# A change to a kernel

A Trainium2 kernel in raw Bass. Each change is traced through the code before it is run; then its result is given, and at the end why.

## The inputs

From the reference program:

~~~python
kernel_name = 'mk_gps_d2_gnn_r8_c6ac77'
~~~

The reference program's inputs, by name, type and shape:

~~~text
x: float32 [1250, 1024]
src: int32 [20000]
dst: int32 [20000]
edge_weight: float32 [20000]
L0_gnn_qmask: float32 [50, 60, 2]
L0_gnn_W1: float32 [1024, 512]
L0_gnn_b1: float32 [512]
L0_gnn_gate_w: float32 [4, 1024, 1]
L0_gnn_gate_b: float32 [4, 1]
L0_mix_Wq: float32 [1024, 1024]
L0_mix_bq: float32 [1024]
L0_mix_Wk: float32 [1024, 1024]
L0_mix_bk: float32 [1024]
L0_mix_Wv: float32 [1024, 1024]
L0_mix_bv: float32 [1024]
L0_mix_Wo: float32 [1024, 1024]
L0_mix_bo: float32 [1024]
L0_ffn_gate: float32 [1024, 8]
L0_ffn_experts_w1: float32 [8, 1024, 512]
L0_ffn_experts_w2: float32 [8, 512, 1024]
L0_ffn_experts_w3: float32 [8, 1024, 512]
L1_gnn_bias: float32 [1024]
L1_mix_q_w: float32 [1024, 1024]
L1_mix_q_b: float32 [1024]
L1_mix_k_w: float32 [1024, 1024]
L1_mix_k_b: float32 [1024]
L1_mix_v_w: float32 [1024, 1024]
L1_mix_v_b: float32 [1024]
L1_mix_o_w: float32 [1024, 1024]
L1_mix_o_b: float32 [1024]
L1_ffn_w_gate: int32 [384, 1024]
L1_ffn_w_up: int32 [384, 1024]
L1_ffn_w_down: int32 [1024, 384]
~~~

## The kernel

This version passes the check below. Parts that the changes do not touch are left out, as marked.

~~~python
from contextlib import contextmanager, ExitStack
import math
import numpy as np
import concourse.bass as bass
from concourse import mybir
F32, F32R, I32, U32, U16, BF16 = (mybir.dt.float32, mybir.dt.float32r, mybir.dt.int32, mybir.dt.uint32,
                                  mybir.dt.uint16, mybir.dt.bfloat16)
ALU = mybir.AluOpType
ACT = mybir.ActivationFunctionType
AX = mybir.AxisListType
P = 128
N = 1250
E = 20000
D = 1024
NH = 512
# ... lines 16 to 19 left out
TM = N
PITCH = -(-N // P) * P
TC = 10
# ... lines 23 to 27 left out
WB = -(-D // TP)
# ... lines 29 to 36 left out
class Signal:
    def __init__(self, sem, order, each):
        self.sem = sem
# ... lines 40 to 43 left out
    def last(self):
        return self.sem, max(self.value.values())
# ... lines 46 to 58 left out
class Phase:
    spent = []
    def __init__(self, nc, tag, wall=True):
        self.nc, self.tag, self.wall, self.ctx, self.sems = nc, tag, wall, ExitStack(), []
    def __enter__(self):
        return self
    def __exit__(self, *a):
        self.ctx.close()
        if a[0] is None:
            self.spent += self.sems
            if self.wall:
                self.nc.all_engine_barrier()
                self.nc.clear_and_free_semaphores(self.spent)
                self.nc.all_engine_barrier()
                self.spent.clear()
    def sem(self, n):
        self.sems.append(self.nc.alloc_semaphore(f"{self.tag}_{n}"))
        return self.sems[-1]
    def raises(self, n, order, each=1):
        return Signal(self.sem(n), order, each)
    def hand_on(self, *signals):
        self.sems = [t for t in self.sems if t not in [g.sem for g in signals]]
        return signals
    def take(self, *signals):
        self.sems += [g.sem for g in signals]
        return signals
    def sb(self, n, shape, d=F32):
        return self.ctx.enter_context(self.nc.sbuf_tensor(f"{self.tag}_{n}", shape, d))
    def banks(self, count):
        return [self.ctx.enter_context(self.nc.psum_tensor(f"{self.tag}_bank{i}", [P, 512], F32))
                for i in range(count)]
    def block(self):
        return Stream(self.nc)
    def branches(self):
        return self.ctx.enter_context(self.nc.Block())
class Room:
    def __init__(self, t):
        self.t, self.used = t.rearrange("p a b -> p (a b)"), 0
    def take(self, shape, dtype):
        size = math.prod(shape[1:]) * (1 if dtype == BF16 else 2)
        t = self.t[0:shape[0], self.used:self.used + size].bitcast(dtype)
        self.used += size
        assert self.used <= self.t.shape[1]
        names = "abc"[:len(shape) - 1]
        dims = {n: k for n, k in zip(names[1:], shape[2:])}
        return t.rearrange(f"p ({' '.join(names)}) -> p {' '.join(names)}", **dims) if dims else t
class Ahead:
    def __init__(self, p, raw, units, name="ahead"):
        self.raw, self.units = raw, units
        self.loaded = [p.raises(f"{name}{s}", [u], 16) for s, u in enumerate(units)]
    def load(self, e, w_dram, s):
        e.dma_start(self.raw[:, s], w_dram[self.units[s]]).then_inc(self.loaded[s].sem, 16)
class Weights:
    def __init__(self, raw, kept, scale=None):
        self.raw, self.hi, self.lo, self.scale = raw, kept[:, 0], kept[:, 1], scale
# ... lines 114 to 125 left out
        self.raw, self.hi, self.lo = raw[:, 0], *place
# ... lines 127 to 134 left out
    (wh, wl), (xh, xl) = w, x
# ... lines 136 to 147 left out
def parts(xh, xl, t, count=KC):
# ... lines 149 to 154 left out
def tokens(c):
    return slice(c * P, c * P + rows_of(c))
# ... lines 157 to 163 left out
class Norm:
# ... lines 165 to 170 left out
    def at(self, t, c):
        return t[0:self.rows(c), c % self.depth:c % self.depth + 1]
    def moments_of(self, e, x, c):
# ... lines 174 to 181 left out
        e.reciprocal(self.at(self.rv, c), self.at(self.ve, c)).then_inc(self.inverse.sem)
    def root(self, e, c):
        e.wait_ge(*self.inverse[c])
        e.activation(self.at(self.y, c), self.at(self.rv, c), ACT.Sqrt).then_inc(self.rooted.sem)
# ... lines 186 to 195 left out
class Resident:
    signals = {}
    def __init__(self, p, units, width, raw, slots, ahead, kept, made=0, more=None, lent=()):
# ... lines 199 to 206 left out
        self.slots, self.raw = slots, raw
        self.loaded = {u: a.loaded[s][u] for a in (ahead, more) if a for s, u in enumerate(a.units)}
# ... lines 209 to 215 left out
    def load(self, e, w_dram, u):
# ... lines 217 to 219 left out
        e.dma_start(self.raw[:, s], w_dram[u]).then_inc(self.signals[s].sem, 16)
    def make_high(self, e, u):
        s = u % self.slots
        e.wait_ge(*self.loaded[u])
# ... lines 224 to 229 left out
    (xh, xl), (wh, wl) = x, w
# ... lines 231 to 234 left out
def sort_and_embed(nc, xh, xl, x_dram, w_dram, bias_dram, x1, res, dram, idx, pay, spill, raw, then, xa, kept, ps, room, place, lent, xb):
    RING, PB, HR, LR, QC, TR, SHIFT = 4, 12, 3, 4, 16, 4, 17
    NB = 102
    NP = -(-NB // PB)
    OVER = -(-2 ** SHIFT // TP)
    GROUPS_AT, SUMS_AT = range(0, 5), range(1, 6)
# ... lines 241 to 247 stand in the diff
        x_in = [p.raises(f"x_in{b}", range(b, TC, RING), 16) for b in range(RING)]
        x_out = [p.raises(f"x_out{b}", range(b, TC, RING), 16) for b in range(RING)]
        x1_out = [p.raises(f"x1_out{b}", range(b, TC, 2), 16) for b in range(2)]
        ld, consts = p.raises("ld", ["bias"], 16), p.raises("consts", ["one", "ident"])
        normed, turned, high, low = (p.raises(n_, C) for n_ in ("normed", "turned", "high", "low"))
        done, evicted, summed = (p.raises(n_, C) for n_ in ("done", "evicted", "summed"))
# ... lines 254 to 256 left out
        last = lambda i: (i, wide(i) // 3 - 1)
# ... lines 258 to 267 left out
        beyond, spread, based, shown, found, offset = (p.raises(n_, [n_]) for n_ in (
            "beyond", "spread", "based", "shown", "found", "offset"))
        hot_turned, gathered = p.raises("hot_turned", QS), p.raises("gathered", QS)
        first = Ahead(p, raw.rearrange("p s (h n) -> p (s h) n", n=NH), U, "first")
# ... lines 272 to 277 stand in the diff
        src, dst, wgt = sb("src", [EP, EK], I32), sb("dst", [EP, EK], I32), sb("wgt", [EP, EK])
        hs, hd = sb("hs", [EP, EK], I32), sb("hd", [EP, EK], I32)
        fs, fd, fhs, fhd = sb("fs", [EP, EK]), sb("fd", [EP, EK]), sb("fhs", [EP, EK]), sb("fhd", [EP, EK])
# ... lines 281 to 283 left out
        hot = room.take([EP, HR, PB, EK], BF16)
# ... lines 285 to 287 left out
        rank, cnt, incl = room.take([EP, EK], F32), room.take([NBUCK, EK], BF16), sb("incl", [NBUCK, EK])
# ... lines 289 to 295 left out
        bk = room.take([P, 2], F32)
        sbi = sb("sbi", [P, 2], I32)
        bkb, far, sbf, offc, offw = (room.take([P, 2], F32) for _ in range(5))
        off = sb("off", [P, 2, 2], I32)
        pos, ob, over, posi, lo7, hi7, idf, hif = fs, fd, wgt, src, hs, hd, fhs, fhd
        px = [two_banks(ps, 2 * b).rearrange("p (k n) -> p k n", n=P) for b in range(2)]
        py, pg = [ps[:, 4 + b] for b in range(2)], two_banks(ps, 6)
# ... lines 303 to 309 left out
        def _(e):
            def load(c):
                if c >= RING:
                    e.wait_ge(*x_out[c % RING][c - RING])
                e.dma_start(slot(c)[0:rows_of(c)], x_dram[tokens(c)]).then_inc(x_in[c % RING].sem, 16)
# ... lines 315 to 334 left out
            for c in C:
# ... lines 336 to 354 left out
                e.dma_start(x1[tokens(c)], x1_of(c)[0:r]).then_inc(x1_out[c % 2].sem, 16)
                e.wait_ge(*summed[c])
                e.dma_start(res[tokens(c)], slot(c)[0:r]).then_inc(x_out[c % RING].sem, 16)
                for i in (2 * c, 2 * c + 1):
                    if i < NP:
                        e.wait_ge(*local[last(i)])
# ... lines 361 to 368 left out
            for c in range(TC - RING, TC - 2):
                e.wait_ge(*x_out[c % RING][c])
            e.wait_ge(*offs["offs"])
            e.wait_ge(*fill.last())
# ... lines 373 to 389 left out
        def _(e):
# ... lines 391 to 430 left out
            for c in C:
# ... lines 432 to 435 left out
                for k in U:
                    if c == 0:
                        e.wait_ge(*w.low[k])
                    y = times(e, [(py[b][0:r], slice(0, NH))], (xh[:, k, tokens(c)], xl[:, k, tokens(c)]),
# ... lines 440 to 445 stand in the diff
                        m = KC * (c - 1) + 2 * (k - KC // 2)
                        for m in range(m, min(m + 2, len(groups))):
                            add(m)
# ... lines 449 to 467 left out
            query.begin(e, ps, xh, xl).then_inc(begun.sem)
        @block.scalar
        def _(e):
            def split(c):
                r = rows_of(c)
                e.wait_ge(*turned[c])
                e.activation(xh[:, :, tokens(c)], px[c % 2][:, :, 0:r], ACT.Copy).then_inc(high.sem)
            def take(m):
                i, j = groups[m]
                e.wait_ge(*ranked[i, j])
                if j == 0 and i >= LR:
                    e.wait_ge(*piece_summed[i - LR])
                    e.wait_ge(*cnt_out[i % LR][i - LR])
                e.activation(flat(loc(i)[:, 3 * j:3 * j + 3]), pg[0:EP + 1, 0:3 * EK], ACT.Copy).then_inc(local.sem)
# ... lines 482 to 502 left out
            e.wait_ge(*ahead.loaded[0][2])
            query.make_hi(e).then_inc(q_high.sem)
        @block.vector
        def _(e):
# ... lines 507 to 528 left out
            def pick(i):
                e.wait_ge(*local[last(i)])
# ... lines 531 to 565 left out
            for c in C:
# ... lines 567 to 629 left out
                if c == 9:
# ... lines 631 to 650 left out
                    e.scalar_tensor_tensor(idx[:], idf[:], float(NCH), hif[:], ALU.mult, ALU.add)
                    e.wait_ge(*q_high["q"])
                    query.make_lo(e).then_inc(q_low.sem)
                e.wait_ge(*done[c])
                if c >= 2:
                    e.wait_ge(*x1_out[b][c - 2])
                if c == TC - 2:
                    e.wait_ge(*x_out[2][6])
# ... lines 659 to 661 left out
                e.tensor_tensor(t, t, x1_of(c)[0:r], ALU.add).then_inc(summed.sem)
# ... lines 663 to 668 left out
                if c == 7:
                    e.scalar_tensor_tensor(key[:], fhd[:], float(TC), fhs[:], ALU.mult, ALU.add)
                    e.scalar_tensor_tensor(pay[:, :, 0], fhs[:], -float(TP), fs[:], ALU.mult, ALU.add)
                    e.scalar_tensor_tensor(pay[:, :, 1], fhd[:], -float(TP), fd[:], ALU.mult, ALU.add)
                    e.tensor_copy(pay[:, :, 2], wgt[:])
# ... lines 674 to 681 stand in the diff
        C, U, HALVES = range(TC), range(KC), [slice(0, D // 2), slice(D // 2, D)]
        n = Norm(p)
        at_in = [p.raises(f"at_in{b}", range(2 - b, TC, 2), 16) for b in range(2)]
        x_in = [p.raises(f"x_in{b}", range(b, TC, 2), 16) for b in range(2)]
        x_out = [p.raises(f"x_out{b}", range(b, TC, 2), 16) for b in range(2)]
        consts = p.raises("consts", ["one", "ident"])
        at_high, at_low = (p.raises(n_, C[1:]) for n_ in ("at_high", "at_low"))
        done, summed = p.raises("done", C), p.raises("summed", C)
        spent, u_high, u_low = (p.raises(n_, range(2)) for n_ in ("spent", "u_high", "u_low"))
        begun = p.raises("begun", ["gate0", "gate1", "up0"])
        normed, turned, high, low = (p.raises(n_, C) for n_ in ("normed", "turned", "high", "low"))
        p.take(*first.loaded, *more.loaded, *at_stored, *base_stored)
        w = Resident(p, KC, D, first.raw, SLOTS, first, kept, MADE, more)
        ahead, up = Ahead(p, raw, range(2)), Weights(raw, kept, then_scale)
        xn = p.sb("xn", [P, D])
        ident = p.sb("ident", [P, P])
        px = [two_banks(ps, 2 * b).rearrange("p (k n) -> p k n", n=P) for b in range(2)]
        py = [two_banks(ps, 4 + 2 * b) for b in range(2)]
        block = p.block()
        @block.sync
        def _(e):
            def load_at(c):
# ... lines 704 to 706 left out
                e.dma_start(ar[:, b, :, 0:r], at[:, :, tokens(c)].rearrange("k p n -> p k n")).then_inc(at_in[b].sem, 16)
            for t in at_stored:
                e.wait_ge(*t.last())
            load_at(1)
            for t in base_stored:
                e.wait_ge(*t.last())
            for c in range(2):
                e.dma_start(xr[0:rows_of(c), c], base[tokens(c)]).then_inc(x_in[c].sem, 16)
            for c in C:
# ... lines 716 to 722 left out
                e.wait_ge(*summed[c])
                e.dma_start(out[tokens(c)], xr[0:r, b]).then_inc(x_out[b].sem, 16)
                if c + 2 < TC:
                    e.wait_ge(*x_out[b][c])
                    e.wait_ge(*normed[c])
                    e.dma_start(xr[0:rows_of(c + 2), b], base[tokens(c + 2)]).then_inc(x_in[b].sem, 16)
# ... lines 729 to 732 left out
        def _(e):
# ... lines 734 to 742 left out
            for c in C:
# ... lines 744 to 746 left out
                if c >= 2:
                    e.wait_ge(*summed[c - 2])
# ... lines 749 to 758 left out
                m.then_inc(done.sem)
            e.wait_ge(*u_low[0])
            e.wait_ge(*summed[TC - 2])
            for t in range(2):
                e.wait_ge(*low[(CUTS[t + 1] - 1) // P])
                product(e, ps[:, 4 + t, 0:width(t)], up.blocks(0, 0, KC), parts(xh, xl, t)).then_inc(begun.sem)
# ... lines 765 to 767 left out
            product(e, ps[:, 0, 0:width(0)], up.blocks(1, 0, KC), parts(xh, xl, 0)).then_inc(begun.sem)
        @block.scalar
        def _(e):
            def split_at(c):
                e.wait_ge(*at_in[c % 2][c])
                e.activation(xh[:, :, tokens(c)], ar[:, c % 2, :, 0:rows_of(c)], ACT.Copy).then_inc(at_high.sem)
            def split(c):
# ... lines 775 to 777 left out
                e.activation(xh[:, :, tokens(c)], px[c % 2][:, :, 0:r], ACT.Copy).then_inc(high.sem)
            for u in range(MADE, KC):
                w.make_high(e, u)
            for c in C:
                if c + 1 < TC:
                    split_at(c + 1)
                else:
                    for s in range(2):
                        e.wait_ge(*spent[s])
                        e.wait_ge(*ahead.loaded[s][s])
# ... lines 788 to 792 left out
        def _(e):
# ... lines 794 to 797 left out
            def evict(c):
# ... lines 799 to 801 left out
                e.wait_ge(*done[c])
                e.tensor_tensor(t, t, py[b][0:r], ALU.add).then_inc(summed.sem)
# ... lines 804 to 828 left out
def project_and_count(nc, tag, at, w_dram, bias_dram, res, dram, c16, first, more, at_stored, xr, halves, ps, ox, ar0):
    SLOTS, MADE, HB, HOT, PAIR = 4, 4, TC // 2, 3, 2
    UN = HB * HOME
    with Phase(nc, tag) as p:
        C, U, HALVES = range(TC), range(KC), [slice(0, D // 2), slice(D // 2, D)]
# ... lines 834 to 840 left out
        x_out = [p.raises(f"x_out{b}", range(b, TC, 3), 16) for b in range(3)]
        s_in, b_in, consts = p.raises("s_in", ["slots"], 16), p.raises("b_in", ["bias"], 16), p.raises("consts", ["iota"])
        at_high, at_low = (p.raises(n_, C[1:]) for n_ in ("at_high", "at_low"))
        based, done, summed = (p.raises(n_, C) for n_ in ("based", "done", "summed"))
# ... lines 845 to 848 left out
        ended, added = p.raises("ended", weighed), p.raises("added", weighed)
        stored = [p.raises(f"stored{b}", range(b, WB, 2), 32) for b in range(2)]
        p.take(*first.loaded, *more.loaded, *at_stored)
        w = Resident(p, KC, D, first.raw, SLOTS, first, halves, MADE, more)
        ar, bias = [ar0, p.sb("ar", [P, KC, P])[:]], p.sb("bias", [P, D])
        other = p.sb("x", [P, 2, KC, P], F32R)
        xh, xl = ([ox[:, h], other[:, h]] for h in range(2))
# ... lines 856 to 862 left out
        py = [two_banks(ps, b) for b in (2, 0)]
# ... lines 864 to 867 left out
        kept = {g: n for n, g in enumerate(weighty)}
# ... lines 869 to 876 left out
        def _(e):
            def load_at(c):
                if c > 2:
                    e.wait_ge(*at_low[c - 2])
                e.dma_start(ar[c % 2][:, :, 0:rows_of(c)], at[:, :, tokens(c)].rearrange("k p n -> p k n")).then_inc(at_in[c % 2].sem, 16)
            def load_x(c):
                if c >= 3:
                    e.wait_ge(*x_out[c % 3][c - 3])
                e.dma_start(xr[0:rows_of(c), c % 3], res[tokens(c)]).then_inc(x_in[c % 3].sem, 16)
            e.dma_start(slots[:], dram["slots"].rearrange("p (c f) -> p c f", f=4)[:, 0:NST]).then_inc(s_in.sem, 16)
            for t in at_stored:
                e.wait_ge(*t.last())
# ... lines 889 to 1011 left out
        def _(e):
# ... lines 1013 to 1038 left out
            def add(sub):
                i, h, f = sub
                if sub in wth:
                    nb = blocks(*sub, WB)
                    e.wait_ge(*ended[sub])
                    if (h, f) == (0, 0) and i >= 2:
                        e.wait_ge(*stored[i % 2][i - 2])
                    o = wacc[0:TP, i % 2, (h * HB + f) * TP:(h * HB + f + nb) * TP].rearrange("p (d n) -> p d n", n=TP)
                    e.tensor_reduce(o, cell(wth[sub] % 2)[:, 0:nb].rearrange("p d a n -> p d n a"), AX.X,
                                    ALU.add).then_inc(added.sem)
# ... lines 1049 to 1052 left out
            def evict(c):
                t = xr[0:rows_of(c), c % 3]
                e.wait_ge(*based[c])
                e.wait_ge(*done[c])
                e.tensor_tensor(t, t, py[c % 2][0:rows_of(c)], ALU.add).then_inc(summed.sem)
# ... lines 1058 to 1088 left out
def scatter(e, p, dram, idx, pay, first, last):
# ... lines 1090 to 1093 left out
    e.wait_ge(*scat[last - 1])
def graph_overflow(nc, dram, c16, spill):
# ... lines 1096 to 1098 left out
    with Phase(nc, "gb") as p:
# ... lines 1100 to 1102 left out
        source, target, scaled, done, added = ([p.sem(f"{n}{h}") for h in range(2)]
# ... lines 1104 to 1160 left out
        def _(e):
            with some(e):
                for h in range(2):
                    e.sem_inc(done[h], 1)
                with e.Fori(0, TURNS) as i:
                    for h in range(2):
# ... lines 1167 to 1175 left out
                        m.then_inc(done[h])
        @block.vector
        def _(e):
            with some(e):
                for h in range(2):
                    e.sem_inc(added[h], 1)
# ... lines 1182 to 1192 left out
                with e.Fori(0, TURNS) as i:
                    for h in range(2):
                        turn(e, done[h], i + 1)
                        hot(i, h)
                    for h in range(2):
                        turn(e, done[h], i + 2)
# ... lines 1199 to 1204 left out
                            i_ = e.tensor_tensor(b, b, pw[2 * h + u // 4][0:TP, u % 4, 0:TP], ALU.add)
                            if u < UN - 1:
                                e.drain()
# ... lines 1208 to 1220 stand in the diff
        for j in J[1:]:
            a, b = 2 * j, 2 * j + 1
            made += [(a, K), (a, V), (b, K), (a, Q), (b, V), (b, Q)]
# ... lines 1224 to 1231 left out
        loaded = [p.raises(f"loaded{s}", line[SLOTS + s::SLOTS], 16) for s in range(SLOTS)]
        arrived = lambda u: first.loaded[nth[u]][u[0] * 3 + u[1]] if nth[u] < SLOTS else loaded[nth[u] % SLOTS][u]
# ... lines 1234 to 1241 left out
        stored = [p.raises(f"stored{t}", range(PAIRS), 16) for t in T]
        kv_mapped = kv_map if softly else kv_raw
        own = lambda n, shape: room.take(shape, F32) if room else p.sb(n, shape)[:]
# ... lines 1245 to 1257 left out
        ar, oh, ol, out_bank = onto
# ... lines 1259 to 1261 left out
        ahead, more = Ahead(p, raw, MADE), Ahead(p, raw, range(4, KC), "more")
# ... lines 1263 to 1273 left out
        def kv_slot(u):
            return 2 * (u[0] % 2) + u[1]
# ... lines 1276 to 1278 left out
        def _(e):
            def load(u):
                n = nth[u]
                if n > SLOTS:
                    e.wait_ge(*low[line[n - SLOTS]])
                e.dma_start(raw[:, n % SLOTS], w_dram[u[0] * 3 + u[1]]).then_inc(loaded[n % SLOTS].sem, 16)
            def load_bias(j):
                e.dma_start(bkv[:], bkv_dram[j:j + 1].broadcast_to([P, 2 * W2])).then_inc(bld.sem, 16)
            def store(q, t):
                e.wait_ge(*at_out[q, t])
                e.dma_start(at[q, :, tile(t)], ats[:, tile(t)]).then_inc(stored[t].sem, 16)
            load((1, V))
            e.dma_start(bq[:], bq_dram, allow_slow_non_contiguous=True).then_inc(ld.sem, 16)
# ... lines 1292 to 1306 left out
            for s in MADE:
                e.wait_ge(*low[line[len(line) - SLOTS + s]])
                ahead.load(e, then, s)
            e.wait_ge(*stored[0][A - 1])
            e.dma_start(ar[:, part], at[part, :, tokens(0)].rearrange("k p n -> p k n")).then_inc(pairs_in.sem, 16)
            for s in MADE:
                e.wait_ge(*o_low[s])
                more.load(e, then, s)
            store(A, 0)
            store(A, 1)
            store(B, 0)
            store(A, 2)
            store(B, 1)
# ... lines 1320 to 1325 stand in the diff
                i.then_inc(consts.sem)
                e.wait_ge(*consts["mask", a])
            e.memset(mf[:], 0.0)
            e.memset(kv[:, 0, :, :, W2:KW].bitcast(F32), 1.0)
            e.memset(kv[:, 1, :, :, W2:KW].bitcast(F32), 0.0).then_inc(consts.sem)
            if beside:
                beside(e, p)
        @block.tensor
        def _(e):
            def query(q, t):
# ... lines 1336 to 1342 left out
                for k in range(KC):
                    e.matmul(o, place[0][:, cut(k)], xl[:, k, tile(t)], start=k == 0, stop=False)
                for k in range(KC):
                    e.matmul(o, place[0][:, cut(k)], xh[:, k, tile(t)], start=False, stop=False)
# ... lines 1347 to 1437 left out
        def _(e):
            def hi(u):
                e.wait_ge(*arrived(u))
                if u[1] == Q:
# ... lines 1442 to 1447 stand in the diff
                e.wait_ge(*(q_done[q, t] if q or t else begun["q"]))
                if q:
                    e.wait_ge(*q_low[q - 1, t])
                if softly:
# ... lines 1452 to 1454 left out
                if softly:
                    e.activation(n, n, ACT.Exp, scale=-1.0).then_inc(q_exp.sem)
            def ask_high(q, t):
                if softly:
# ... lines 1459 to 1462 left out
            def den(q, t):
                if softly:
# ... lines 1465 to 1486 left out
            def out_hi(s):
                e.wait_ge(*ahead.loaded[s][s])
                e.wait_ge(*kv_done[J[-1], TC - 1])
                out.make_hi(e, s).then_inc(o_high.sem)
            def pairs_high():
                e.wait_ge(*pairs_in["pairs"])
                e.wait_ge(*q_done[B, 2])
                e.activation(oh[:, part], ar[:, part], ACT.Copy).then_inc(at_high.sem)
# ... lines 1495 to 1504 left out
            for t in xr_free if softly else ():
                e.wait_ge(*t.last())
# ... lines 1507 to 1561 left out
        def _(e):
            def lo(u):
                e.wait_ge(*high[u])
                e.tensor_tensor(held(1, u), raw[:, nth[u] % SLOTS], held(0, u).bitcast(F32), ALU.subtract).then_inc(low.sem)
            def answer(q, t):
# ... lines 1567 to 1572 left out
            def evict(q, t):
# ... lines 1574 to 1580 left out
                if q:
                    e.wait_ge(*stored[t][q - 1])
# ... lines 1583 to 1625 left out
            def pairs_low():
                e.wait_ge(*at_high["pairs"])
                e.tensor_tensor(ol[:, part], ar[:, part], oh[:, part].bitcast(F32), ALU.subtract).then_inc(at_low.sem)
# ... lines 1629 to 1633 left out
            for t in xr_free:
                e.wait_ge(*t.last())
# ... lines 1636 to 1699 left out
EX = 8
TOP = 2
NTILE = (TOP * N + EX * (P - 1)) // P
SEATS = (TC + 1) * P
SPARE = NTILE - (TOP * N + P - 1) // P
HID = 512
HC = HID // P
UNITS = KC + HC
FIRST = 4
def graph_layer(nc, tag, g, cnt, dram, zero, seats, res, res_stored, rows, xn, gate_dram, gate, logits, given):
    HOPS, HALF, RING, LATE, JOINT = 4, TC // 2, 4, 2, 3
    HWID = (HALF * TP, HALF * TP)
    K, T = range(HOPS), range(TC)
    ABW = -(-HALF * TP // 4) * 2
    with Phase(nc, tag) as p:
# ... lines 1715 to 1732 left out
        EARLY = T[:HALF]
        norm = Norm(p, EARLY, node_rows, HALF)
        x_in = [p.raises(f"x_in{c}", [c], 32) for c in T]
        added, scaled, x_out = p.raises("added", EARLY), p.raises("scaled", EARLY), [p.raises(f"x_out{c}", [c], 32) for c in EARLY]
# ... lines 1737 to 1763 left out
                e.dma_start(g[:, c], dram["x1"][c * TP:c * TP + P]).then_inc(x1_first.sem, 16)
# ... lines 1765 to 1768 left out
                e.dma_start(g[:, c], dram["x1"][c * TP:c * TP + P]).then_inc(x1s.sem, 16)
            move(e, g[:, TC - 1], dram["x1"][nodes(TC - 1)], x1_last.sem)
# ... lines 1771 to 1890 left out
        def _(e):
# ... lines 1892 to 1894 left out
            def copy_row(h, name):
                e.wait_ge(*ab_done[name])
                for n, b in enumerate(AB[h]):
                    at, w = h * HALF * TP + n * ABW, min(ABW, HALF * TP - n * ABW)
# ... lines 1899 to 1948 left out
        def _(e):
# ... lines 1950 to 2080 left out
            def last(d):
                e.wait_ge(*ended[d])
                update(1, [d])
# ... lines 2084 to 2097 left out
def route(nc, tag, g, res, gate, logits, seats, seat, answer, share, plan, rows, early, x_in, w_dram, exraw, given, blank):
    with Phase(nc, tag) as p:
        C, U, H, M = range(TC), range(KC), TC - len(x_in), logits.shape[1]
        p.take(*x_in)
        n = Norm(p, C[H:], node_rows)
        x_out = [p.raises(f"x_out{c}", [c], 32) for c in C[H:]]
        added, normed = (p.raises(n_, C[H:]) for n_ in ("added", "normed"))
        turned, copied = (p.raises(n_, C[M:]) for n_ in ("turned", "copied"))
        PAIRS = range(TC // 2)
# ... lines 2107 to 2110 left out
        summed, totals = p.raises("summed", PAIRS), p.raises("totals", ["all"])
# ... lines 2112 to 2114 left out
        at, af = p.sb("at", [TP, TC, EX], U32), p.sb("af", [TP, TC, EX])
        df, ex, sums = (p.sb(n_, [TP, TC]) for n_ in ("df", "ex", "sums"))
        hot, picked = p.sb("hot", [TP, TOP, TC, EX]), p.sb("picked", [TP, TOP, TC, EX])
        sel, place = p.sb("sel", [TP, TC, EX], BF16), p.sb("place", [TP, TC, EX])
        io, step, before, tri, ones, ident = (given[n_] for n_ in ("io", "step", "before", "tri", "ones", "ident"))
        first, shift = p.sb("first", [TP, EX]), p.sb("shift", [TP, EX])
# ... lines 2121 to 2334 left out
def experts(nc, tag, seats, served, w_dram, plan, raw, units_in, xr, xr_free, raw_, then):
    RING = 6
    STEPS = range(NTILE + 1)
    with Phase(nc, tag) as p:
        T = range(NTILE)
# ... lines 2340 to 2342 left out
        loaded = [p.raises(f"loaded{u}", T, 16) for u in range(UNITS)]
# ... lines 2344 to 2347 left out
        ahead = Ahead(p, raw_, range(4))
# ... lines 2349 to 2355 left out
        xh, xl = p.sb("xh", [P, 2, KC, P], F32R), p.sb("xl", [P, 2, KC, P], F32R)
# ... lines 2357 to 2362 left out
        py = p.ctx.enter_context(nc.psum_tensor(f"{tag}_py", [P, 2, HID], F32))
# ... lines 2364 to 2367 left out
        def _(e):
            units, news = {}, {}
            def load_x(i):
# ... lines 2371 to 2373 left out
                e.dma_start(xr[:, i % 2], seats[bass.ds(start, P)]).then_inc(x_in[i % 2].sem, 16)
            def store_y(i):
                e.wait_ge(*served_[i])
                e.dma_start(served[i * P:(i + 1) * P], y[i % 2]).then_inc(y_out[i % 2].sem, 16)
            def load(i, u):
                if i:
                    e.wait_ge(*low[i - 1, u])
                e.dma_start(raw[u], w_dram[bass.ds(units[i] + u, 1)].rearrange("a p n -> p (a n)"),
                            **(dict(cond=news[i] > 0) if i or u < FIRST else {})).then_inc(loaded[u].sem, 16)
            for t in xr_free:
                e.wait_ge(*t.last())
# ... lines 2385 to 2405 left out
            e.wait_ge(*y_out[1].last())
# ... lines 2407 to 2463 left out
        def _(e):
            def make_high(unit):
                n = turn[unit]
                e.wait_ge(*loaded[unit[1]][unit[0]])
# ... lines 2468 to 2525 left out
                        split_h(i)
                if u == UNITS - 1 and i + 1 < NTILE:
                    split_h(i + 1)
# ... lines 2529 to 2535 stand in the diff
        got = [[p.raises(f"got{k}{b}", range(b, TC, 2), 16) for b in range(2)] for k in range(TOP)]
        x_in = [p.raises(f"x_in{b}", range(b, TC, 3), 32) for b in range(3)]
        x_out = [p.raises(f"x_out{b}", range(b, TC, 3), 32) for b in range(3)]
# ... lines 2539 to 2541 left out
        done, summed, added = (p.raises(n_, C) for n_ in ("done", "summed", "added"))
        SLOTS = 4
        p.take(*first.loaded, *res_stored, served_last)
# ... lines 2545 to 2550 stand in the diff
        bias, bias2 = p.sb("bias", [P, D]), xn[:, 1]
        ident = p.sb("ident", [P, P])
        px = [two_banks(ps, 2 * b).rearrange("p (k n) -> p k n", n=P) for b in range(2)]
        py = [two_banks(ps, 4 + 2 * b) for b in range(2)]
        block = p.block()
        @block.sync
        def _(e):
            def load(c):
                if c >= 3:
                    e.wait_ge(*x_out[c % 3][c - 3])
                move(e, xr[:, c % 3], res[nodes(c)], x_in[c % 3].sem)
            for t in res_stored:
                e.wait_ge(*t.last())
            load(0)
            for u in range(SLOTS, SLOTS + 2):
                w.load(e, w_dram, u)
            load(1)
            for u in range(SLOTS + 2, KC):
                w.load(e, w_dram, u)
            e.wait_ge(*served_last.last())
# ... lines 2571 to 2576 left out
            for c in C:
                e.wait_ge(*added[c])
                move(e, res[nodes(c)], xr[:, c % 3], x_out[c % 3].sem)
# ... lines 2580 to 2582 left out
        def _(e):
            def gather(c):
# ... lines 2585 to 2587 left out
                for k in range(TOP):
                    e.indirect_dma_start(y[:, k, b], None, served, bass.IndirectOffsetOnAxis(
                        answer[:, k, c:c + 1].bitcast(U32), 0)).then_inc(got[k][b].sem, 16)
            identity(e, ident, consts)
            e.wait_ge(*served_last.last())
# ... lines 2593 to 2596 left out
        def _(e):
# ... lines 2598 to 2607 left out
            for c in C:
                r, b = TP, c % 2
                e.wait_ge(*low[c])
                if c >= 2:
                    e.wait_ge(*summed[c - 2])
                order = U if c < TC - 1 else [SLOTS, *(k for k in U if k != SLOTS)]
                for k in order:
# ... lines 2615 to 2617 left out
                        e.wait_ge(*w.low[k])
                    m = times(e, [(py[b][0:r, cut], cut) for cut in HALVES],
                              (xh[:, k, nodes(c)], xl[:, k, nodes(c)]), (w.hi[k], w.lo[k]),
# ... lines 2621 to 2626 stand in the diff
            e.wait_ge(*q_low["q"])
            query.begin(e, ps, xh, xl).then_inc(begun.sem)
        @block.scalar
        def _(e):
# ... lines 2631 to 2634 left out
            e.activation(warm[0:TP], share[:, 0, 0:1], ACT.Sqrt)
            for u in range(SLOTS):
# ... lines 2637 to 2647 left out
            e.wait_ge(*ahead.loaded[0][2])
            query.make_hi(e).then_inc(q_high.sem)
        @block.vector
        def _(e):
            def mix(c):
# ... lines 2653 to 2659 left out
                e.scalar_tensor_tensor(t, y1, share[0:r, 1, c:c + 1], t, ALU.mult, ALU.add).then_inc(mixed.sem)
                e.drain()
                n.moments_of(e, t, c)
            def scale(c):
# ... lines 2664 to 2666 left out
                n.scale(e, xn[0:r, c % 2], xr[0:r, c % 3], c).then_inc(normed.sem)
# ... lines 2668 to 2672 left out
            def evict(c):
                r, b = TP, c % 2
                e.wait_ge(*done[c])
                t = xr[0:r, c % 3]
                e.tensor_tensor(t, t, py[b][0:r], ALU.add).then_inc(summed.sem)
                e.drain()
                e.tensor_tensor(t, t, bias[0:r], ALU.add).then_inc(added.sem)
            for u in range(SLOTS):
# ... lines 2681 to 2692 left out
            for c in C:
# ... lines 2694 to 2696 left out
                    scale(c + 1)
                    split(c + 1)
                else:
# ... lines 2700 to 2707 stand in the diff
    HALVES = [slice(0, D // 2), slice(D // 2, D)]
    with Phase(nc, tag) as p:
        p.take(*first.loaded, *res_stored, begun, normed_low)
        w = Weights(raw, kept, scale)
        ups = [(i, t) for i in U for t in T]
        loaded = [p.raises(f"loaded{s}", range(s + 2, units, 2), 16) for s in range(2)]
# ... lines 2714 to 2717 left out
        gate_done = lambda i, t: gated[i, t] if i or t > 1 else begun[f"gate{t}"]
        up_done = lambda i, t: upped[i, t] if i or t else begun["up0"]
        silu, hidden, h_high, h_low = (p.raises(n, ups) for n in ("silu", "hidden", "h_high", "h_low"))
        x_in = [p.raises(f"x_in{b}", range(b, TC, 3), 16) for b in range(3)]
        stored = [p.raises(f"stored{b}", range(b, TC, 3), 16) for b in range(3)]
        done, summed = p.raises("done", C), p.raises("summed", C)
        dr = [raw[:, 2], raw[:, 3], xr[:, 2].bitcast(dtype)]
# ... lines 2725 to 2728 left out
        bank = [ps[:, b] for b in range(8)]
# ... lines 2730 to 2732 left out
        def _(e):
            def load(c):
                if c >= 3:
                    e.wait_ge(*stored[c % 3][c - 3])
                e.dma_start(xr[0:rows_of(c), c % 3], res[tokens(c)]).then_inc(x_in[c % 3].sem, 16)
            for u in range(2, units):
# ... lines 2739 to 2743 left out
                e.dma_start(w.raw[:, u % 2], up_dram[u]).then_inc(loaded[u % 2].sem, 16)
            for t in res_stored:
                e.wait_ge(*t.last())
# ... lines 2747 to 2750 left out
            for c in C:
                e.wait_ge(*summed[c])
                e.dma_start(out[tokens(c)], xr[0:rows_of(c), c % 3]).then_inc(stored[c % 3].sem, 16)
                if c + 3 < TC:
                    load(c + 3)
            for c in range(TC - 3, TC):
                e.wait_ge(*stored[c % 3][c])
        @block.tensor
        def _(e):
            e.wait_ge(*normed_low.last())
# ... lines 2761 to 2775 left out
            for c in C:
# ... lines 2777 to 2782 left out
                if c >= 4:
                    e.wait_ge(*summed[c - 4])
# ... lines 2785 to 2787 left out
                m.then_inc(done.sem)
        @block.scalar
        def _(e):
            def split(u):
                e.wait_ge(*loaded[u % 2][u])
# ... lines 2793 to 2810 left out
        def _(e):
# ... lines 2812 to 2831 left out
            for c in C:
                r, b = rows_of(c), c % 4
                e.wait_ge(*x_in[c % 3][c])
                e.wait_ge(*done[c])
# ... lines 2836 to 2838 left out
                i.then_inc(summed.sem)
def build(nc, io):
    SCALE = 1.0 / 127.0
    dram = lambda n, shape, d=F32: nc.dram_tensor("scratch_" + n, shape, d).ap()
    slots = dram("slots", (P, NCH * 4))
    graph = dict(src=io["src"], dst=io["dst"], edge_weight=io["edge_weight"], slots=slots,
# ... lines 2845 to 2848 left out
    graph["cnts"] = dram("cnts", (102, EK), BF16)
    graph["weights"] = graph["wmat"][0:D, 0:D].rearrange("(k p) n -> k p n", p=P)
    x1, res, at = dram("x1", (N, NH)), dram("res", (N, D)), dram("at", (KC, P, TM))
    seats, served = dram("seats", (EX * SEATS + SPARE * P + TOP * TC * P, D)), dram("served", (NTILE * P, D))
    with ExitStack() as ctx:
        sb = lambda n, shape, d=F32: nc.sbuf_tensor(n, shape, d)
        spill = ctx.enter_context(sb("spill", [P, 1], I32))
        seat, answer = ctx.enter_context(sb("seat", [P, TOP, TC], I32)), ctx.enter_context(sb("answer", [P, TOP, TC], I32))
        share = ctx.enter_context(sb("share", [TP, TOP, TC]))
        plan = ctx.enter_context(sb("plan", [1, 3, NTILE], I32))
        raw = ctx.enter_context(sb("raw", [P, 4, D]))[:]
        xr = ctx.enter_context(sb("xr", [P, 3, D]))[:]
        @contextmanager
        def halves(layer):
            with sb(f"kept{layer}", [P, 2, 4, D], F32R) as kept, \
                    nc.psum_tensor(f"ps{layer}", [P, 8, D // 2], F32) as ps:
                yield kept[:], ps[:]
# ... lines 2866 to 2869 left out
        with sb("counts", [P, TC, N], U16) as cnt:
            with halves(0) as (kept, ps), sb("ox", [P, 2, KC, P], F32R) as ox, sb("ar0", [P, KC, P]) as ar0:
                place = [flat(ox[:, h]) for h in range(2)]
# ... lines 2873 to 2884 stand in the diff
            graph_overflow(nc, graph, cnt, spill)
            with sb("g", [P, TC, NH]) as g, sb("exlast", [P, UNITS - FIRST, D]) as last, \
                    sb("gate", [P, KC, EX]) as gate, sb("logits", [TP, 3, EX]) as logits, \
                    ExitStack() as more:
                rows = [xr[:, 0], xr[:, 1], xr[:, 2], raw[:, 1], raw[:, 2], last[:, 5], last[:, 6], last[:, 7],
                        xr[:, 0], xr[:, 1]]
                early = last[:, 0:TC // 2]
                given = {n: more.enter_context(sb(n, shape, d)) for n, shape, d in (
                    ("ident", [P, P], F32), ("tri", [TP, TP], BF16), ("ones", [TP, TP], BF16), ("io", [TP, EX], F32),
                    ("step", [TP, NTILE], F32), ("before", [TP, TC // 2 + 1, EX], BF16))}
                given.update(seat=seat, answer=answer)
                x_in, early_stored = graph_layer(nc, "gl", g, cnt, dict(x1=x1, gate_w=io["gate_w"], gate_b=io["gate_b"]),
                                                 raw[:, 0], seats[0:EX * SEATS + SPARE * P], res, res_stored, rows, early,
                                                 io["gate"], gate, logits, given)
                with sb("exfirst", [P, FIRST, D]) as begin:
                    exraw = [begin[:, u] for u in range(FIRST)] + [last[:, u] for u in range(UNITS - FIRST)]
                    res_stored, units_in = route(nc, "ro", g, res, gate, logits, seats, seat, answer, share, plan, rows,
                                                 early, x_in, io["experts"], exraw, given, raw[:, 0])
                    res_stored = early_stored + res_stored
                    ahead, served_last = experts(nc, "ex", seats, served, io["experts"], plan, exraw, units_in, xr, res_stored, raw,
                                    graph["weights"])
# ... lines 2906 to 2918 stand in the diff
                      raw.bitcast(I32), ahead, res_stored, xr, kept, ps, begun, normed_low)
def kernel(**a):
    import numpy as _np
# ... lines 2922 to 2933 left out
    ins = dict(
        x=g("x"),
        src=g("src").reshape(EP, EK), dst=g("dst").reshape(EP, EK), edge_weight=g("edge_weight").reshape(EP, EK),
        w1=g("L0_gnn_W1").reshape(KC, P, NH), b1=line(g("L0_gnn_b1")),
# ... lines 2938 to 2944 left out
        gnn_bias=line(g("L1_gnn_bias")),
# ... lines 2946 to 2952 left out
    io = {n: nc.dram_tensor("in_" + n, v.shape, mybir.dt.from_np(v.dtype), kind="ExternalInput").ap()
          for n, v in ins.items()}
    io["out"] = nc.dram_tensor("out_y", (N, D), F32, kind="ExternalOutput").ap()
# ... lines 2956 to 2959 left out
~~~

## The check

Each version is built for the chip and then run in the instruction-level simulator with its race detector on. The run must end, and the outputs must be finite and agree with the reference within bounds. A version can fail by a data race, a semaphore race, a deadlock, NaN or inf, wrong values, a read of memory that it has not written, or a refusal by the build. The simulator fills memory that was never written with NaN and refuses most reads of bytes that still belong to an earlier tile.

## Change 1, to the kernel above

~~~diff
--- before.py
+++ after.py
@@ -241,7 +241,7 @@
     TURN_AT = {4: range(0, 2), 5: range(2, 4), 6: range(4, 7), 7: range(7, 10)}
     GATHER_AT = {6: range(0, 4), 7: range(4, 7), 8: range(7, 10)}
     assert all(v * OVER >> SHIFT == v // TP for v in range(N)) and EP < P and EK < 256 and EP < 256 and EK % QC == 0
-    with Phase(nc, "em") as p:
+    with Phase(nc, "em", wall=False) as p:
         sb = p.sb
         C, U = range(TC), range(KC)
         n = Norm(p)
@@ -272,6 +272,7 @@
         w = Resident(p, KC, NH, first.raw, KC, first, kept)
         ahead, query = Ahead(p, raw, [2, 0, 1, 3]), Query(raw, place)
         q_high, q_low, begun = (p.raises(n_, ["q"]) for n_ in ("q_high", "q_low", "begun"))
+        slot_free = p.raises("slot_free", range(3))
         xb, xn = flat(xb), room.take([P, 2, D], F32)
         x1s, bias = room.take([P, 2, NH], F32), sb("bias", [P, NH])
         ident = sb("ident", [P, P])
@@ -440,6 +441,8 @@
                               (w.hi[k], w.lo[k]), k == 0, k == KC - 1)
                     if k == KC - 1:
                         y.then_inc(done.sem)
+                    elif c == TC - 1 and k % 2:
+                        y.then_inc(slot_free.sem)
                     if c in GROUPS_AT and KC * c + k < len(groups):
                         count(KC * c + k)
                     if c in SUMS_AT and k >= KC // 2:
@@ -674,8 +677,8 @@
                     e.memset(pay[:, :, 3], 0.0)
         assert [c % RING for c in (TC - 2, TC - 1)] == [0, 1] and 6 % RING == 2
         stored = x_out[0:2] + x1_out
-        p.hand_on(*ahead.loaded, *stored, begun)
-    return ahead, stored, begun
+        p.hand_on(*ahead.loaded, *stored, begun, slot_free, done, summed)
+    return ahead, stored, begun, [slot_free[s] for s in range(3)] + [done[TC - 1]], [slot_free, done], summed
 def project(nc, tag, at, xh, xl, w_dram, base, out, raw, first, more, at_stored, base_stored, then, then_scale, xr, kept, ps, ar):
     SLOTS, MADE, BEGUN = 4, 4, 4
     with Phase(nc, tag, wall=False) as p:
@@ -1208,13 +1211,13 @@
                         i_.then_inc(added[h])
                         e.drain()
                 e.tensor_copy(counted, cacc[:, 0:NBUCK * TP]).then_inc(counts.sem)
-def attention(nc, tag, xh, xl, at, w_dram, bq_dram, bkv_dram, softly, raw, first, then, xr, xr_free, kept, ps, begun, place, onto, beside=None, taken=(), room=None):
+def attention(nc, tag, xh, xl, at, w_dram, bq_dram, bkv_dram, softly, raw, first, then, xr, xr_free, kept, ps, begun, place, onto, slots_free, freed, settled, beside=None, taken=(), room=None):
     PAIRS, SLOTS, RING = KC, 4, 3
     W2, KW, KP = 2 * P, 2 * P + 2, 2 * P + 16
     K, V, Q = 0, 1, 2
     MADE = range(4)
     with Phase(nc, tag) as p:
-        p.take(*first.loaded, *taken, begun)
+        p.take(*first.loaded, *taken, *freed, begun, settled)
         J, C, T = range(PAIRS // 2), range(TC), range(NT)
         A, B = PAIRS - 2, PAIRS - 1
         made = [(0, K), (0, V), (1, K), (1, V), (1, Q)]
@@ -1320,6 +1323,7 @@
             store(B, 2)
         @block.gpsimd
         def _(e):
+            e.wait_ge(*settled.last())
             for a in range(2):
                 for b in range(2):
                     i = e.memset(mask[64 * a:64 * a + 64, 64 * b:64 * b + 64], 1.0 if a == b else 0.0)
@@ -1442,6 +1446,8 @@
                     e.wait_ge(*q_done[u[0] - 1, 2])
                 elif u[0] >= 2:
                     e.wait_ge(*kv_done[u[0] // 2 - 1, TC - 1])
+                else:
+                    e.wait_ge(*slots_free[kv_slot(u)])
                 e.activation(held(0, u), raw[:, nth[u] % SLOTS], ACT.Copy).then_inc(high.sem)
             def ask(q, t):
                 b, o, f, n = bq[:, q:q + 1], q_bank(q, t), qf[:, tile(t)], qn[:, tile(t)]
@@ -2529,7 +2535,7 @@
         p.hand_on(*ahead.loaded, y_out[0])
     return ahead, y_out[0]
 def serve(nc, tag, xh, xl, served, answer, share, w_dram, bias_dram, bias2_dram, res, raw, first, res_stored, then, xr, served_last, kept, ps, place):
-    with Phase(nc, tag) as p:
+    with Phase(nc, tag, wall=False) as p:
         C, U = range(TC), range(KC)
         HALVES = [slice(0, D // 2), slice(D // 2, D)]
         n = Norm(p, rows=node_rows)
@@ -2545,6 +2551,7 @@
         w = Resident(p, KC, D, first.raw, SLOTS, first, kept, lent=[place])
         ahead, query = Ahead(p, raw, [2, 0, 1, 3]), Query(raw, place)
         spent, q_high, q_low, begun = (p.raises(n_, ["q"]) for n_ in ("spent", "q_high", "q_low", "begun"))
+        slot_free = p.raises("slot_free", range(SLOTS))
         warm = p.sb("warm", [P, 1])
         y = p.sb("y", [P, TOP, 2, D])
         xn = p.sb("xn", [P, 2, D])
@@ -2621,6 +2628,8 @@
                               k == order[0], k == order[-1])
                     if c == TC - 1 and k == SLOTS:
                         m.then_inc(spent.sem)
+                    if c == TC - 1 and k < SLOTS:
+                        m.then_inc(slot_free.sem)
                 m.then_inc(done.sem)
                 if c == 0:
                     turn(1)
@@ -2700,8 +2709,8 @@
                     e.wait_ge(*q_high["q"])
                     query.make_lo(e).then_inc(q_low.sem)
                 evict(c)
-        p.hand_on(*ahead.loaded, *x_out, begun)
-    return ahead, x_out, begun
+        p.hand_on(*ahead.loaded, *x_out, begun, slot_free, added)
+    return ahead, x_out, begun, [slot_free[s] for s in range(SLOTS)], [slot_free], added
 def gated_mlp(nc, tag, xh, xl, up_dram, down_dram, hc, dtype, scale, res, out, raw, first, res_stored, xr, kept, ps, begun, normed_low):
     units = 2 * hc
     T, C, U = range(NT), range(TC), range(hc)
@@ -2873,12 +2882,12 @@
                 with sb("packed", [P, 6, EK]) as packed, normed(0) as (xh, xl):
                     pay = packed[0:EP, 0:4].rearrange("p f k -> p (f k)").rearrange("p (k f) -> p k f", f=4)
                     idx, packed = packed[0:EP, 4].bitcast(I32), flat(packed)
-                    ahead, x_stored, begun = sort_and_embed(nc, xh, xl, io["x"], io["w1"], io["b1"], x1, res, graph, idx,
+                    ahead, x_stored, begun, slots_free, freed, settled = sort_and_embed(nc, xh, xl, io["x"], io["w1"], io["b1"], x1, res, graph, idx,
                                                             pay, spill, raw, io["qkv0"], xr, kept, ps, Room(cnt[:]),
                                                             place, packed, ar0[:])
                     (ahead, more), at_stored = attention(
                         nc, "m0", xh, xl, at, io["qkv0"], io["bq0"], io["bkv0"], True, raw, ahead, io["wo0"], xr,
-                        x_stored, kept, ps, begun, place, (ar0[:], ox[:, 0], ox[:, 1], 2),
+                        x_stored, kept, ps, begun, place, (ar0[:], ox[:, 0], ox[:, 1], 2), slots_free, freed, settled,
                         lambda e, p: scatter(e, p, graph, idx, pay, 0, EK), x_stored, Room(cnt[:]))
                 res_stored = project_and_count(nc, "o0", at, io["wo0"], io["bo0"], res, graph, cnt, ahead, more, at_stored,
                                                xr, kept, ps, ox[:], ar0[:])
@@ -2906,13 +2915,14 @@
         with halves(1) as (kept, ps), normed(1) as (xh, xl):
             with sb("place1", [P, 2, D], F32R) as place:
                 place = [place[:, h] for h in range(2)]
-                ahead, res_stored, begun = serve(nc, "se", xh, xl, served, answer, share, graph["weights"], io["gnn_bias"],
+                ahead, res_stored, begun, slots_free, freed, settled = serve(nc, "se", xh, xl, served, answer, share, graph["weights"], io["gnn_bias"],
                                                  io["bo1"], res, raw, ahead, res_stored, io["qkv1"], xr, served_last, kept, ps,
                                                  place)
                 with sb("ar", [P, 2, KC, P]) as ar:
                     (ahead, more), at_stored = attention(nc, "m1", xh, xl, at, io["qkv1"], io["bq1"], io["bkv1"], False, raw,
                                                          ahead, io["wo1"], xr, res_stored, kept, ps, begun, place,
-                                                         (ar[:, 0], xh[:, :, tokens(0)], xl[:, :, tokens(0)], 4))
+                                                         (ar[:, 0], xh[:, :, tokens(0)], xl[:, :, tokens(0)], 4),
+                                                         slots_free, freed, settled)
                     ahead, res_stored, begun, normed_low = project(nc, "o1", at, xh, xl, io["wo1"], res, res, raw.bitcast(I32), ahead, more,
                                                        at_stored, res_stored, io["ffn_up"], SCALE, xr, kept, ps, ar)
             gated_mlp(nc, "ff", xh, xl, io["ffn_up"], io["ffn_down"], 3, I32, SCALE, res, io["out"],
~~~

### Trace

1. The diff, in order.
- `em` becomes `wall=False`, so its closing barriers and semaphore clear go.
- `slot_free` over `range(3)` is added in `em`.
- Tensor raises it at `c == TC - 1 and k % 2`, except at the last `k`.
- `em` hands on `slot_free, done, summed`, and returns four slot waits, two freed signals and `summed`.
- `attention` takes `slots_free, freed, settled`, and adopts the semaphores.
- GpSimd in `attention` first waits on `settled.last()`.
- Scalar's `hi(u)` gains a wait on `slots_free[kv_slot(u)]` for pairs 0 and 1.
- `se` becomes `wall=False`, gets `slot_free` over 4 slots raised at `k < SLOTS`, and returns `added` as `settled`.
- The two call sites pass the values on.

2. Counts of `slot_free` in `em`. At `c = 9`, `k` takes 0..7. `k = 7` goes to `done`; `k = 1, 3, 5` raise `slot_free` to 1, 2, 3. This matches `range(3)`. `first` views raw as `p (s h) n`, so each D-wide slot holds two NH-wide units: slot 0 ends its use at `k = 1`, slot 1 at 3, slot 2 at 5, slot 3 at 7. The fourth entry is `done[TC - 1]`. The increments come from one tensor stream, and matmuls complete in program order as the Trainium skill's TensorE page states. No miscount.

3. Counts in `se`. At `c = 9` the order is `[4, 0, 1, 2, 3, 5, 6, 7]`. `k = 4` raises `spent`; `k = 0..3` raise `slot_free` to 1..4 in order. `m.then_inc(done.sem)` acts on the last `k = 7`, which carries neither. Each instruction has one increment. This closes.

4. `hi(u)` in `attention`. `made` begins `(0,K), (0,V), (1,K), (1,V), (1,Q)`. `kv_slot` gives 0, 1, 2, 3 for the K and V units, all indices inside the list of four. Q units take the other branch, into `place`. Does Scalar overwrite `kept` while tensor still reads it? The new wait covers each slot. The low half is written by Vector in `lo(u)` after `high[u]`, hence after the same wait.

5. Raw slots. `Ahead(p, raw, [2, 0, 1, 3])` puts unit 2, `(0,Q)`, in raw slot 0, and `(1,V)` is the fifth, back in slot 0. `load((1, V))` skips the `n > SLOTS` wait. Who orders it after `query.make_lo`, which reads raw slot 0? In `em`, Sync waits on `summed[9]` before the last `res` store, and Vector issues `make_lo` before that sum. In `se`, Sync waits on `added[9]`, raised by `evict(9)` after `make_lo`. Closed for both.

6. SBUF given back by the phases. `Phase.__exit__` closes `self.ctx` with or without a wall, so `attention` tiles lie over `em` or `se` tiles. Sync's `bq` load follows `summed[9]` or `added[9]`. Scalar's `ask` reads `bq`, whose load is issued behind those waits; a wait on `ld` for that operand puts it later too, though its line is left out. Vector waits on `xr_free` before its first writes to these tiles, and the last of those stores is issued after `summed[9]` or `added[9]`. GpSimd memsets `mask`, `mf` and `kv` after `settled.last()`. So the last vector accesses are covered.

7. PSUM. In `em`, `py[1]` is bank 5 for `c = 9`; in `se` it is banks 6 and 7. The K and V matmuls that read the low half need `low[u]`, which Vector raises after its last eviction. `query(0, 1)` and `query(0, 2)` need only `place` and `xh, xl`. Their banks and waits are in left-out lines, so no finding rests on them.

8. Semaphores. `spent` is the class list, so the `em` semaphores are cleared at the wall of `attention`. `hand_on` removes `slot_free, done, summed`, and `take(*first.loaded, *taken, *freed, begun, settled)` adds them once each. In `se`, `freed` is `[slot_free]` and `settled` is `added`, likewise once each. No clear comes before a wait.

9. The removed barrier also carried Sync's last waits to every engine: `e.wait_ge(*x_out[c % RING][c])`, `e.wait_ge(*offs["offs"])`, `e.wait_ge(*fill.last())`. Sync reaches them after `summed[9]`. Does GpSimd still inherit them? Its new wait is only `settled.last()`, a Vector increment to 10. That increment covers a DMA whose completion Sync awaits afterwards only as far as Vector itself had learned of it, as it had of `x_out[2][6]`.

10. What depends on them? GpSimd calls `beside(e, p)`, which is `scatter(e, p, graph, idx, pay, 0, EK)`, writing edge records into graph DRAM. `idx` and `pay` are made by Vector before `summed[9]`, so those are ordered. A `fill` transfer that prepares the destination would have to land before the scatter. The Trainium skill's DMA page states that nothing orders DMAs across the 16 engines and that the author's ordering is the completion semaphore. GpSimd's printed lines hold no wait on `fill`; the transfer, its destination and the GpSimd body of `em` are left out.

11. The same question for `offs`: `off` is an `em` tile made with `sb`, and a DMA apparently reads it. After the phase closes, its bytes may lie under a tile that GpSimd writes after `settled`. Only Sync is seen to await `offs`. No printed line of GpSimd awaits `offs` itself. The address overlap cannot be formed from the printed lines.

12. DRAM and `xr` after `se`: `x_out` is handed on as `res_stored`, and Scalar or Vector waits on `xr_free` before reuse. The `served` gathers are complete before `mix`, which precedes `added[9]`. This side looks closed.

13. Weighing. The counts, raw slots, `kept` slots and semaphore ownership hold. The weak place is the `em` to `m0` passage: Sync's ends of `fill` and `offs` used to reach GpSimd through the barrier and now have no visible path, while GpSimd begins memsets and the scatter on Vector's signal alone. If these touch the same bytes, the first failure is an unordered pair of accesses, whatever the timing. A left-out GpSimd wait could close it, so the forecast leans moderately to a data race.

Verdict before the run: it fails with a data race (chance of passing: 46 in 100).

### Result

The version passed the check.

## Why change 1 passed

A near version failed with a data race:

~~~text
RaceCondition: Single-core race (core 0)
WRITE(m0_kv) without proper synchronization with prior op READ(em_bias) which is DVE instruction #215, but this WRITE is only synchronized with DVE instructions through #214.
Prior Instruction I-1435 : DVE TensorTensor wait:S[em_x1_out1]>=64 out=[dt.float32@xr_set+2560:[[3072, 98], [1, 512]]] in=[dt.float32@ps0_set+2560:[[4096, 98], [1, 512]], dt.float32@em_bias_set:[[512, 98], [1, 512]]] op=AluOpType.add  update:S[em_evicted]++1
Current Instruction I-1559 :  PL Memset out=[dt.float32@m0_kv_set+256:[[3264, 128], [272, 6], [1, 2]]] mode=Const constant=1065353216 
~~~

From that version to this one (the hunks that bear on the fault; 3 others are left out):

~~~diff
--- before.py
+++ after.py
@@ -678,6 +678,6 @@
         assert [c % RING for c in (TC - 2, TC - 1)] == [0, 1] and 6 % RING == 2
         stored = x_out[0:2] + x1_out
-        p.hand_on(*ahead.loaded, *stored, begun, slot_free, done)
-    return ahead, stored, begun, [slot_free[s] for s in range(3)] + [done[TC - 1]], [slot_free, done]
+        p.hand_on(*ahead.loaded, *stored, begun, slot_free, done, summed)
+    return ahead, stored, begun, [slot_free[s] for s in range(3)] + [done[TC - 1]], [slot_free, done], summed
 def project(nc, tag, at, xh, xl, w_dram, base, out, raw, first, more, at_stored, base_stored, then, then_scale, xr, kept, ps, ar):
     SLOTS, MADE, BEGUN = 4, 4, 4
@@ -1212,5 +1212,5 @@
                         e.drain()
                 e.tensor_copy(counted, cacc[:, 0:NBUCK * TP]).then_inc(counts.sem)
-def attention(nc, tag, xh, xl, at, w_dram, bq_dram, bkv_dram, softly, raw, first, then, xr, xr_free, kept, ps, begun, place, onto, slots_free, freed, beside=None, taken=(), room=None):
+def attention(nc, tag, xh, xl, at, w_dram, bq_dram, bkv_dram, softly, raw, first, then, xr, xr_free, kept, ps, begun, place, onto, slots_free, freed, settled, beside=None, taken=(), room=None):
     PAIRS, SLOTS, RING = KC, 4, 3
     W2, KW, KP = 2 * P, 2 * P + 2, 2 * P + 16
@@ -1218,5 +1218,5 @@
     MADE = range(4)
     with Phase(nc, tag) as p:
-        p.take(*first.loaded, *taken, *freed, begun)
+        p.take(*first.loaded, *taken, *freed, begun, settled)
         J, C, T = range(PAIRS // 2), range(TC), range(NT)
         A, B = PAIRS - 2, PAIRS - 1
@@ -1324,5 +1324,5 @@
         @block.gpsimd
         def _(e):
-            e.wait_ge(*begun["q"])
+            e.wait_ge(*settled.last())
             for a in range(2):
                 for b in range(2):
@@ -2883,10 +2883,10 @@
                     pay = packed[0:EP, 0:4].rearrange("p f k -> p (f k)").rearrange("p (k f) -> p k f", f=4)
                     idx, packed = packed[0:EP, 4].bitcast(I32), flat(packed)
-                    ahead, x_stored, begun, slots_free, freed = sort_and_embed(nc, xh, xl, io["x"], io["w1"], io["b1"], x1, res, graph, idx,
+                    ahead, x_stored, begun, slots_free, freed, settled = sort_and_embed(nc, xh, xl, io["x"], io["w1"], io["b1"], x1, res, graph, idx,
                                                             pay, spill, raw, io["qkv0"], xr, kept, ps, Room(cnt[:]),
                                                             place, packed, ar0[:])
                     (ahead, more), at_stored = attention(
                         nc, "m0", xh, xl, at, io["qkv0"], io["bq0"], io["bkv0"], True, raw, ahead, io["wo0"], xr,
-                        x_stored, kept, ps, begun, place, (ar0[:], ox[:, 0], ox[:, 1], 2), slots_free, freed,
+                        x_stored, kept, ps, begun, place, (ar0[:], ox[:, 0], ox[:, 1], 2), slots_free, freed, settled,
                         lambda e, p: scatter(e, p, graph, idx, pay, 0, EK), x_stored, Room(cnt[:]))
                 res_stored = project_and_count(nc, "o0", at, io["wo0"], io["bo0"], res, graph, cnt, ahead, more, at_stored,
~~~

The place easiest to break is tile space that `em` gives back. `Phase.__exit__` closes the tiles even with `wall=False`, so an `m0` tile can lie on `em_bias`, and the GpSimd stream starts with memsets that need no input. The line that holds it is `e.wait_ge(*settled.last())`, where `settled` is `summed` in `em` and `added` in `se`.

The near version waited on `begun["q"]` there. Tensor raises `begun` with `query.begin`, which needs `q_low` (that wait is printed in `se`; in `em` the lines before `query.begin` are left out). Vector raises `q_low` in `query.make_lo`, ahead of `e.wait_ge(*done[c])` and the last eviction. The message fits: sync reaches only DVE #214 (likely `make_lo`), while #215, I-1435, reads `em_bias` on 98 partitions (1250 − 9·128) and raises `em_evicted`. The memset of `m0_kv`, I-1559, was free to overwrite it. Before the change, the barriers of `em` protected this pair. `summed` reaches 10 only in the later add, so the new wait covers #215.

The deciding rule comes from the message and the code: a wait covers a DVE stream only as far as the DVE instruction that raised it or, for a signal that another engine raises, the last DVE instruction which that engine had waited for. `slot_free` and `done[TC - 1]` guard `kept` likewise, and `hand_on` with `take` moves the live semaphores to the clear at the end of `m0`.

On a chip. No chip run of this version is shown, and a pass in the simulator leaves that open.

The trace in hindsight. Step 13 went wrong. Step 13 turned "Only Sync is seen to await `offs`" and the same for `fill` into a forecast of a data race, although neither an address overlap nor a shared DRAM range had been formed. The printed lines showed a missing visible path, not an unordered pair, and the run reports none; what orders those transfers stays unknown. The printed evidence pointed the other way: each place that could be traced had closed.

Step 6 did reach the real risk, and its `settled.last()` finding is right, but it did not say why an earlier signal such as `begun` falls short.

Step 2 names the wrong buffer. `slot_free` guards `kept`, which the matmuls read as `w.hi[k], w.lo[k]`; `first.raw` is only the staging area. The counts 1, 2, 3 and `done[TC - 1]` are correct, but the layout of `kept` in `em` is not printed.

To carry over. When a phase's closing barrier is removed, take each engine's first write into reused tile space and check that its wait is raised at or after the last old access on every engine that used those tiles; a signal from another engine covers Vector only up to the Vector instruction it waited for.
